# A change to a kernel

A Trainium2 kernel in raw Bass. Each change is traced through the code before it is run; then its result is given, and at the end why.

## The inputs

From the reference program:

~~~python
kernel_name = 'mk_gnn_resnorm_d1_gnn_r8_62d724'
~~~

The reference program's inputs, by name, type and shape:

~~~text
x: float32 [8192, 256]
src: int32 [131072]
dst: int32 [131072]
edge_attr_64: float32 [131072, 64]
L0_gnn_w_e: float32 [64, 256]
L0_gnn_b_e: float32 [256]
L0_gnn_w1: float32 [256, 256]
L0_gnn_b1: float32 [256]
L0_gnn_w2: float32 [256, 256]
L0_gnn_b2: float32 [256]
L0_gnn_bn1_g: float32 [256]
L0_gnn_bn1_b: float32 [256]
L0_gnn_in_w: float32 [768, 256]
L0_gnn_in_b: float32 [768]
L0_gnn_out_w: float32 [256, 256]
L0_gnn_out_b: float32 [256]
L0_gnn_bn2_g: float32 [256]
L0_gnn_bn2_b: float32 [256]
L0_gnn_m_w1: float32 [256, 512]
L0_gnn_m_b1: float32 [512]
L0_gnn_m_w2: float32 [512, 256]
L0_gnn_m_b2: float32 [256]
L0_gnn_bn3_g: float32 [256]
L0_gnn_bn3_b: float32 [256]
~~~

## The kernel

This version passes the check below. Parts that the changes do not touch are left out, as marked.

~~~python
from contextlib import ExitStack
import concourse.bass as bass
from concourse import mybir
fp32 = mybir.dt.float32
f32r = mybir.dt.float32r
i32 = mybir.dt.int32
ALU = mybir.AluOpType
ACT = mybir.ActivationFunctionType
AX = mybir.AxisListType
N, C, E, ED = 8192, 256, 131072, 64
H, NPG = 4, 32
DH = C // H
CC = C // 128
P = 128
TG = 8
GE = TG * P
NG = E // GE
PG = TG // 2
NP = NG * PG
IT = 32
GI = NG // IT
PI = GI * PG
NB = N // IT
NX = 8
NEA = 3
AHEAD = 3
SLACK = 2
BN_SCALE = 1.0 / (1.0 + 1e-5) ** 0.5
LN_EPS = 1e-5
PER = N // NG
V_INB, V_B1, V_B2, V_G1, V_A1, V_OB, V_G2, V_A2, V_MB1, V_MB2, V_G3, V_A3 = (
    0, 6, 8, 10, 12, 14, 16, 18, 20, 24, 26, 28)
NV = 30
NODE_STEPS = 14
LAST_START = 4 * (NG - 1) + 11
NODE_START = [PI * (j + 1) + 14 for j in range(IT - 1)] + [LAST_START]
SLOTS = LAST_START + NODE_STEPS
def nodes_in(slot):
    return [(j, slot - at) for j, at in enumerate(NODE_START) if 0 <= slot - at < NODE_STEPS]
class Kept:
    pass
def gnn_layer(nc, t, out):
    k = Kept()
    k.t, k.out = t, out
    k.sum_dram = nc.dram_tensor("sum_dram", (N, C), fp32, kind="Internal").ap()
    k.oT_dram = nc.dram_tensor("oT_dram", (IT, P, CC, NB), fp32, kind="Internal").ap()
    with ExitStack() as ctx:
        def sb(name, shape, dt=fp32):
            return ctx.enter_context(nc.sbuf_tensor(name, shape, dt))
        k.bank = [ctx.enter_context(nc.psum_tensor(f"bank{n}", [P, 512], fp32)) for n in range(8)]
        k.EA, k.G, k.X = k.bank[0:3], k.bank[3:5], k.bank[5:8]
# ... lines 52 to 54 left out
        k.vecT = sb("vecT", [P, NV])
        k.s12 = sb("s12", [P, 8])
        k.c0, k.c3, k.mb1 = sb("c0", [P, CC]), sb("c3", [P, CC]), sb("mb1", [P, 4])
# ... lines 58 to 67 left out
        k.iwT, k.owT = sb("iwT", [P, CC, 3 * C]), sb("owT", [P, CC, C])
# ... lines 69 to 76 left out
        k.xT = sb("xT", [P, 3, CC, NB])
        k.qT, k.kT = sb("qT", [P, CC, NB]), sb("kT", [P, CC, NB])
        k.vn = sb("vn", [P, 2, C])
# ... lines 80 to 82 left out
        k.on = sb("on", [P, 2 * C])
        k.oT = sb("oT", [P, 2, CC, NB])
        k.h1, k.o, k.z = sb("h1", [P, CC, NB]), sb("o", [P, CC, NB]), sb("z", [P, CC, NB])
        k.h2 = sb("h2", [P, 4, NB])
# ... lines 87 to 92 left out
def program(nc, k):
    t, EA, G, X = k.t, k.EA, k.G, k.X
    aggT, ident, vecT, s12 = k.aggT, k.ident, k.vecT, k.s12
    xg, ea, mh, ml, onehot = k.xg, k.ea, k.mh, k.ml, k.onehot
    with ExitStack() as ctx:
        def sem(name):
            return ctx.enter_context(nc.semaphore(name))
# ... lines 100 to 108 left out
        s_bias = sem("s_biases_made")
# ... lines 110 to 117 left out
        s_q, s_qc, s_kk, s_kc, s_v, s_vc = (sem(n) for n in (
            "s_q", "s_q_copied", "s_k", "s_k_copied", "s_v", "s_v_copied"))
        s_sc, s_dif, s_exp, s_prob, s_soft = (sem(n) for n in (
            "s_scores", "s_scores_shifted", "s_exp", "s_probs", "s_softmax_chain"))
        s_av, s_on, s_oT, s_oc = (sem(n) for n in ("s_o", "s_o_copied", "s_o_transposed",
                                                   "s_oT_copied"))
        s_ost = [sem(f"s_oT_stored_{n}") for n in range(2)]
        s_p1, s_h1, s_p2, s_o, s_z = (sem(n) for n in ("s_w1_product", "s_h1", "s_w2_product",
                                                       "s_out_made", "s_z"))
        s_p3, s_h2, s_p4 = sem("s_m1_product"), sem("s_h2"), sem("s_m2_product")
        s_xn = [sem(f"s_x_rows_{n}") for n in range(2)]
        s_r, s_st, s_mv, s_log, s_root, s_rs, s_y = (sem(n) for n in (
            "s_row", "s_stats", "s_variance", "s_log_variance", "s_root", "s_rstd_chain", "s_y"))
# ... lines 131 to 137 left out
        def _(sp):
            def load_ea(n):
                if n >= NEA:
                    sp.wait_ge(s_prod, 2 * (n - NEA) + 2)
                sp.dma_start(ea[:, n % NEA, :], t["ea"][n, :, :]).then_inc(s_ea[n % NEA], 16)
            def load_xT(i):
                if i >= 3:
                    sp.wait_ge(s_o, i - 2)
                    sp.wait_ge(s_v, i - 2)
                sp.dma_start(k.xT[:, i % 3, :, :], t["xT"][i, :, :, :]).then_inc(s_xT[i % 3], 16)
            def preload(i):
                if i >= 2:
                    sp.wait_ge(s_pre[i % 2], 16 * (i // 2))
                sp.dma_start(aggT[:, :, i * NB:(i + 1) * NB],
                             t["xT"][i, :, :, :]).then_inc(s_pre[i % 2], 16)
            sp.dma_start(k.srcs[:, 0:8 * TG], t["srcs"][:, 0:8 * TG]).then_inc(s_src, 16)
            sp.dma_start(k.dst_g[:, :], t["dst_g"]).then_inc(s_dstg, 16)
# ... lines 155 to 161 left out
            for slot in range(SLOTS):
                i, p = slot // PI, slot % PI
                if slot % PG == 2 and slot // PG + 2 < NG:
                    load_ea(slot // PG + 2)
                if p == 4 and 1 <= i <= IT:
                    sp.wait_ge(s_oc, i)
                    sp.dma_start(k.oT_dram[i - 1, :, :, :], k.oT[:, (i - 1) % 2, :, :]
                                 ).then_inc(s_ost[(i - 1) % 2], 16)
                if p == 6 and i + AHEAD < IT:
                    preload(i + AHEAD)
                if p == 12 and i + 1 < IT:
                    load_xT(i + 1)
                for j, step in nodes_in(slot):
                    if step == 4:
                        if j >= 2:
                            sp.wait_ge(s_r, j - 1)
                        sp.dma_start(k.xn[:, j % 2, :, :], x_blocks[j, :, :, :]
                                     ).then_inc(s_xn[j % 2], 16)
                    if step == 13:
                        sp.wait_ge(s_y, j + 1)
                        sp.dma_start(out_blocks[j, :, :, :], k.y[:, j % 2, :, :]
                                     ).then_inc(s_out[j % 2], 16)
            def stored():
                for n in range(2):
                    sp.wait_ge(s_out[n], 16 * (IT // 2))
                    sp.wait_ge(s_ost[n], 16 * (IT // 2))
            with sp.If(sp.value_load(k.bad_i[0:1, 0:1], min_val=0, max_val=1) > 0):
                stored()
# ... lines 190 to 220 left out
        def _(act):
            nc.scalar.preload_act_table_set("natural_log_exp_and_others")
            act.dma_start(k.we[:, :], t["we"]).then_inc(s_we, 16)
            act.dma_start(k.be_raw[:, :, :], t["be"]).then_inc(s_be, 16)
            act.dma_start(vecT[:, :], t["vec"]).then_inc(s_vec, 16)
            act.dma_start(k.iwT[:, :, :], t["in_w"]).then_inc(s_in, 16)
            act.dma_start(k.gammas[:, :, :], t["gammas"]).then_inc(s_gam, 16)
            act.dma_start(k.owT[:, :, :], t["out_w"]).then_inc(s_ow, 16)
# ... lines 229 to 232 left out
            def seed(q):
                act.wait_ge(s_xg[q % NX], 32 * (q // NX + 1))
                if q >= 3:
                    act.wait_ge(s_ml, q - 2)
                else:
                    act.wait_ge(s_set, 1)
                nc.scalar.copy(EA[q % 3][:, :], xg[:, q % NX, :]).then_inc(s_seed, 1)
            def high(q):
                act.wait_ge(s_prod, q // 2 + 1)
                if q >= 4:
                    act.wait_ge(s_seg, q - 3)
                nc.scalar.activation(mh[:, q % 4, :], EA[q % 3][:, :], ACT.Relu
                                     ).then_inc(s_mh, 1)
            def copy_agg(n):
                act.wait_ge(s_seg, 4 * n + 4)
                if n >= 1:
                    act.wait_ge(s_aggT, n)
                nc.scalar.copy(k.agg[:, :], G[n % 2][:, 0:C]).then_inc(s_agg, 1)
            def biased(to, of, bias, func):
                for c in range(CC):
                    ins = nc.scalar.activation(to[:, c, :], of[:, c * NB:(c + 1) * NB], func,
                                               bias=bias[:, c:c + 1])
                return ins
            def attention(i, p):
                if p == 9:
                    act.wait_ge(s_q, i + 1)
                    if i >= 1:
                        act.wait_ge(s_sc, i)
                    biased(k.qT, X[1], vecT[:, V_INB:V_INB + 2], ACT.Identity).then_inc(s_qc, 1)
                if p == 10:
                    act.wait_ge(s_kk, i + 1)
                    biased(k.kT, X[0], vecT[:, V_INB + 2:V_INB + 4], ACT.Identity
                           ).then_inc(s_kc, 1)
                if p == 11:
                    act.wait_ge(s_v, i + 1)
                    if i >= 1:
                        act.wait_ge(s_av, i)
                    nc.scalar.copy(k.vn[:, :, :].rearrange("p b c -> p (b c)"), X[2][:, :]
                                   ).then_inc(s_vc, 1)
                if p == 13:
                    act.wait_ge(s_dif, i + 1)
                    nc.scalar.activation(k.ex[:, :, :], k.dif[:, :, :], ACT.Exp,
                                         scale=DH ** -0.5).then_inc(s_exp, 1)
                if p == PI:
                    act.wait_ge(s_av, i + 1)
                    if i >= 1:
                        act.wait_ge(s_oT, i)
                    nc.scalar.copy(k.on[:, :], X[0][:, :]).then_inc(s_on, 1)
                if p == PI + 2:
                    act.wait_ge(s_oT, i + 1)
                    if i >= 2:
                        act.wait_ge(s_p2, i - 1)
                        act.wait_ge(s_ost[i % 2], 16 * (i // 2))
                    nc.scalar.copy(k.oT[:, i % 2, :, :].rearrange("p c n -> p (c n)"), X[0][:, :]
                                   ).then_inc(s_oc, 1)
            def node(j, step):
                A, B = (X[2], X[1]) if j < IT - 1 else (EA[0], EA[1])
                if step == 1:
                    act.wait_ge(s_p1, j + 1)
                    if j >= 1:
                        act.wait_ge(s_p2, j)
                    biased(k.h1, A, vecT[:, V_B1:V_B1 + 2], ACT.Relu).then_inc(s_h1, 1)
                if step == 5:
                    act.wait_ge(s_o, j + 1)
                    if j >= 1:
                        act.wait_ge(s_p4, j)
                    else:
                        act.wait_ge(s_bias, 1)
                    for c in range(CC):
                        ins = nc.scalar.activation(k.z[:, c, :], k.o[:, c, :], ACT.Identity,
                                                   bias=k.c3[:, c:c + 1], scale=s12[:, 4 + c:5 + c])
                    ins.then_inc(s_z, 1)
                if step in (6, 7):
                    half = step - 6
                    act.wait_ge(s_p3, 2 * j + half + 1)
                    if j >= 1:
                        act.wait_ge(s_p4, j)
                    biased(k.h2[:, 2 * half:2 * half + 2, :], (A, B)[half],
                           k.mb1[:, 2 * half:2 * half + 2], ACT.Relu).then_inc(s_h2, 1)
                if step == 12:
                    act.wait_ge(s_mv, j + 1)
                    if j >= 1:
                        act.wait_ge(s_rs, 3 * j)
                    nc.scalar.activation(k.logv[:, :], k.mv[:, :, 1], ACT.Ln, bias=k.eps[:, 0:1]
                                         ).then_inc(s_log, 1)
                    act.wait_ge(s_log, j + 1)
                    nc.scalar.activation(k.root[:, :], k.logv[:, :], ACT.Exp, scale=-0.5
                                         ).then_inc(s_root, 1)
            for slot in range(SLOTS):
                i, p = slot // PI, slot % PI
                if slot % 2 == 0 and slot < NP:
                    seed(slot)
                if 2 <= slot < NP + 2:
# ... lines 326 to 340 left out
        def _(dve):
            made = [0]
            def step_of(ins):
                ins.then_inc(s_own, 1)
                made[0] += 1
            def settle():
                dve.wait_ge(s_own, made[0])
# ... lines 348 to 389 left out
            def weights(slot):
# ... lines 391 to 406 left out
                if slot == 4:
# ... lines 408 to 411 left out
                    nc.vector.tensor_tensor(k.fold[:, :], s12[:, 2:4], vecT[:, V_OB:V_OB + 2],
                                            ALU.mult)
                    step_of(nc.vector.tensor_tensor(k.c3[:, :], vecT[:, V_A1:V_A1 + 2],
                                                    vecT[:, V_A2:V_A2 + 2], ALU.add))
                    settle()
                    step_of(nc.vector.tensor_tensor(k.c0[:, :], k.c0[:, :], k.fold[:, :], ALU.add))
                    settle()
                    step_of(nc.vector.tensor_tensor(k.c0[:, :], k.c0[:, :], k.c3[:, :], ALU.add))
                if slot == 5:
                    settle()
                    dve.wait_ge(s_fold, 1)
                    nc.vector.tensor_tensor(k.c0[:, :], k.c0[:, :], X[1][:, 0:2], ALU.add
                                            ).then_inc(s_c0, 1)
                    dve.wait_ge(s_c0, 1)
                    step_of(nc.vector.tensor_tensor(k.c3[:, :], k.c0[:, :],
                                                    vecT[:, V_MB2:V_MB2 + 2], ALU.add))
                    settle()
                    step_of(nc.vector.tensor_tensor(k.c3[:, :], k.c3[:, :], s12[:, 4:6], ALU.mult))
                    settle()
                    nc.vector.tensor_tensor(k.c3[:, :], k.c3[:, :], vecT[:, V_A3:V_A3 + 2],
                                            ALU.add)
                if slot == 6:
                    dve.wait_ge(s_mc, 1)
                    nc.vector.tensor_tensor(k.mb1[:, :], X[1][:, 4:8], vecT[:, V_MB1:V_MB1 + 4],
                                            ALU.add).then_inc(s_bias, 1)
            def low(q):
                dve.wait_ge(s_mh, q + 1)
                nc.vector.scalar_tensor_tensor(ml[:, q % 4, :], EA[q % 3][:, :], 0.0,
                                               mh[:, q % 4, :].bitcast(fp32), ALU.max,
                                               ALU.subtract).then_inc(s_ml, 1)
            def make_onehot(n):
                if n >= 2:
                    dve.wait_ge(s_seg, 4 * (n - 1))
                nc.vector.tensor_tensor(
                    onehot[:, n % 2, :, :],
                    G[n % 2][:, 2 * P:3 * P].unsqueeze(1).to_broadcast([P, TG, P]),
                    k.rel[:, n, :].unsqueeze(2).to_broadcast([P, TG, P]),
                    ALU.is_equal).then_inc(s_hot, 1)
            def add_agg(n):
                at = nc.vector.value_load(k.base_i[0:1, n:n + 1], min_val=0, max_val=N - P)
                dve.wait_ge(s_aggT, n + 1)
                if n >= 1:
                    dve.wait_ge(s_added, n)
                ahead = min(n // GI + AHEAD, IT)
                dve.wait_ge(s_pre[0], 16 * ((ahead + 1) // 2))
                dve.wait_ge(s_pre[1], 16 * (ahead // 2))
                window = aggT[:, :, bass.ds(at, P)]
                nc.vector.tensor_tensor(window,
                                        G[n % 2][:, 0:C].rearrange("p (c n) -> p c n", n=P),
                                        window, ALU.add).then_inc(s_added, 1)
            def attention(i, p):
                scores = [X[n][:, 0:H * NPG].rearrange("p (h n) -> p h n", n=NPG)
                          for n in range(2)]
                if p == 12:
                    dve.wait_ge(s_sc, i + 1)
                    for n in range(2):
                        ins = nc.vector.tensor_reduce(k.mx[:, H * n:H * n + H], scores[n],
                                                      AX.X, ALU.max)
                    ins.then_inc(s_soft, 1)
                    dve.wait_ge(s_soft, 4 * i + 1)
                    for n in range(2):
                        ins = nc.vector.tensor_tensor(
                            k.dif[:, H * n:H * n + H, :], scores[n],
                            k.mx[:, H * n:H * n + H].unsqueeze(2).to_broadcast([P, H, NPG]),
                            ALU.subtract)
                    ins.then_inc(s_dif, 1)
                if p == 14:
                    dve.wait_ge(s_exp, i + 1)
                    nc.vector.tensor_reduce(k.sm[:, :], k.ex[:, :, :], AX.X, ALU.add
                                            ).then_inc(s_soft, 1)
                    dve.wait_ge(s_soft, 4 * i + 2)
                    nc.vector.reciprocal(k.rs[:, :], k.sm[:, :]).then_inc(s_soft, 1)
                    dve.wait_ge(s_soft, 4 * i + 3)
                    nc.vector.tensor_tensor(k.prob[:, :, :], k.ex[:, :, :],
                                            k.rs[:, :].unsqueeze(2).to_broadcast([P, 2 * H, NPG]),
                                            ALU.mult).then_inc(s_soft, 1)
                    dve.wait_ge(s_soft, 4 * i + 4)
                    if i >= 1:
                        dve.wait_ge(s_av, i)
                    nc.vector.transpose(k.probT[:, :, :].rearrange("p h n -> p (h n)"),
                                        k.prob[:, :, :].rearrange("p h n -> p (h n)")
                                        ).then_inc(s_prob, 1)
            def node(j, step):
                A, B = (X[2], X[1]) if j < IT - 1 else (EA[0], EA[1])
                if step == 4:
                    dve.wait_ge(s_p2, j + 1)
                    if j >= 1:
                        dve.wait_ge(s_p3, 2 * j)
                        dve.wait_ge(s_z, j)
                    for c in range(CC):
                        ins = nc.vector.scalar_tensor_tensor(
                            k.o[:, c, :], k.xT[:, j % 3, c, :], s12[:, 6 + c:7 + c],
                            B[:, c * NB:(c + 1) * NB], ALU.mult, ALU.add)
                    ins.then_inc(s_o, 1)
                if step == 10:
                    dve.wait_ge(s_p4, j + 1)
                    dve.wait_ge(s_xn[j % 2], 16 * (j // 2 + 1))
                    if j >= 1:
                        dve.wait_ge(s_y, j)
                    nc.vector.tensor_tensor(k.r[:, :, :].rearrange("p b c -> p (b c)"), A[:, :],
                                            k.xn[:, j % 2, :, :].rearrange("p b c -> p (b c)"),
                                            ALU.add).then_inc(s_r, 1)
                if step == 11:
                    dve.wait_ge(s_r, j + 1)
                    for b in range(2):
                        ins = nc.vector.bn_stats(k.stats[:, b, :], k.r[:, b, :])
                    ins.then_inc(s_st, 1)
                    dve.wait_ge(s_st, j + 1)
                    for b in range(2):
                        ins = nc.vector.bn_aggr(k.mv[:, b, :], k.stats[:, b, :])
                    ins.then_inc(s_mv, 1)
                if step == 13:
                    var = k.mv[:, :, 1]
                    dve.wait_ge(s_root, j + 1)
                    nc.vector.scalar_tensor_tensor(k.fix[:, :], k.root[:, :], -0.5, k.root[:, :],
                                                   ALU.mult, ALU.mult).then_inc(s_rs, 1)
                    dve.wait_ge(s_rs, 3 * j + 1)
                    nc.vector.scalar_tensor_tensor(k.fix[:, :], var, LN_EPS, k.fix[:, :],
                                                   ALU.add, ALU.mult).then_inc(s_rs, 1)
                    dve.wait_ge(s_rs, 3 * j + 2)
                    nc.vector.scalar_tensor_tensor(k.rstd[:, :], k.fix[:, :], 1.5, k.root[:, :],
                                                   ALU.add, ALU.mult).then_inc(s_rs, 1)
                    dve.wait_ge(s_rs, 3 * j + 3)
                    if j >= 2:
                        dve.wait_ge(s_out[j % 2], 16 * (j // 2))
                    for b in range(2):
                        ins = nc.vector.tensor_scalar(k.y[:, j % 2, b, :], k.r[:, b, :],
                                                      k.mv[:, b, 0:1], k.rstd[:, b:b + 1],
                                                      ALU.subtract, ALU.mult)
                    ins.then_inc(s_y, 1)
# ... lines 542 to 561 left out
        def _(pe):
            def product(to, blocks, stationary, moving, start=True, stop=True):
                for c in range(blocks):
                    ins = nc.tensor.matmul(to, stationary(c), moving(c),
                                           start=start and c == 0, stop=stop and c == blocks - 1)
                return ins
# ... lines 568 to 596 left out
            def sum_pair(q):
                n, j = q // PG, q % PG
                if j == 0:
                    pe.wait_ge(s_hot, n + 1)
                pe.wait_ge(s_ml, q + 1)
                for two in range(2):
                    for half in (mh, ml):
                        ins = nc.tensor.matmul(G[n % 2][:, 0:C], onehot[:, n % 2, 2 * j + two, :],
                                               half[:, q % 4, two * C:(two + 1) * C],
                                               start=j == 0 and two == 0 and half is mh,
                                               stop=j == PG - 1 and two == 1 and half is ml)
                ins.then_inc(s_seg, 1)
            def transpose_agg(n):
                pe.wait_ge(s_agg, n + 1)
                for c in range(CC):
                    ins = nc.tensor.transpose(G[n % 2][:, c * P:(c + 1) * P],
                                              k.agg[:, c * P:(c + 1) * P], ident[:, :])
                ins.then_inc(s_aggT, 1)
            def weights(slot):
                if slot == 4:
                    pe.wait_ge(s_scaled, 1)
                    pe.wait_ge(s_vec, 16)
                    for b in range(CC):
                        ins = product(X[1][:, b:b + 1], CC,
                                      lambda c: k.owT[:, c, b * P:(b + 1) * P],
                                      lambda c: vecT[:, V_INB + 4 + c:V_INB + 5 + c])
                    ins.then_inc(s_fold, 1)
                if slot == 6:
                    pe.wait_ge(s_c0, 1)
                    pe.wait_ge(s_m1, 16)
                    for b in range(4):
                        ins = product(X[1][:, 4 + b:5 + b], CC,
                                      lambda c: k.m1[:, c, b * P:(b + 1) * P],
                                      lambda c: k.c0[:, c:c + 1])
                    ins.then_inc(s_mc, 1)
            def attention(i, p):
                xT = k.xT[:, i % 3, :, :]
                if p in (8, 9):
                    n = p - 8
                    if n == 0:
                        pe.wait_ge(s_xT[i % 3], 16 * (i // 3 + 1))
                        if i == 0:
                            pe.wait_ge(s_in, 16)
                            pe.wait_ge(s_bias, 1)
                        if i >= 2:
                            pe.wait_ge(s_h2, 2 * (i - 1))
                    elif i >= 1:
                        pe.wait_ge(s_oc, i)
                    for b in range(CC):
                        o = n * C + b * P
                        ins = product((X[1], X[0])[n][:, b * NB:(b + 1) * NB], CC,
                                      lambda c: k.iwT[:, c, o:o + P], lambda c: xT[:, c, :])
                    ins.then_inc((s_q, s_kk)[n], 1)
                if p == 10:
                    if i >= 2:
                        pe.wait_ge(s_r, i - 1)
                    for b in range(2):
                        ins = product(X[2][:, b * C:(b + 1) * C], CC,
                                      lambda c: xT[:, c, b * P:(b + 1) * P],
                                      lambda c: k.iwT[:, c, 2 * C:3 * C])
                    ins.then_inc(s_v, 1)
                if p == 11:
                    pe.wait_ge(s_qc, i + 1)
                    pe.wait_ge(s_kc, i + 1)
                    for b in range(2):
                        for h in range(H):
                            at, c = DH * (h % 2), h // 2
                            col = (2 * b + c) * NPG
                            for n in range(4):
                                o = b * P + n * NPG
                                ins = nc.tensor.matmul(
                                    X[h % 2][n * NPG:(n + 1) * NPG, col:col + NPG],
                                    k.qT[at:at + DH, c, o:o + NPG], k.kT[at:at + DH, c, o:o + NPG],
                                    start=True, stop=True)
                    ins.then_inc(s_sc, 1)
                if p == 15:
                    pe.wait_ge(s_prob, i + 1)
                    pe.wait_ge(s_vc, i + 1)
                    for b in range(2):
                        for h in range(H):
                            for n in range(4):
                                r = slice(n * NPG, (n + 1) * NPG)
                                ins = nc.tensor.matmul(
                                    X[0][r, b * C + h * DH:b * C + (h + 1) * DH],
                                    k.probT[r, H * (h % 2) + 2 * b + h // 2, :],
                                    k.vn[r, b, h * DH:(h + 1) * DH], start=True, stop=True)
                    ins.then_inc(s_av, 1)
                if p == PI + 1:
                    pe.wait_ge(s_on, i + 1)
                    for c in range(CC):
                        for b in range(2):
                            ins = nc.tensor.transpose(
                                X[0][:, c * NB + b * P:c * NB + (b + 1) * P],
                                k.on[:, b * C + c * P:b * C + (c + 1) * P], ident[:, :])
                    ins.then_inc(s_oT, 1)
            def node(j, step):
                A, B = (X[2], X[1]) if j < IT - 1 else (EA[0], EA[1])
                if step == 0:
                    pe.wait_ge(s_added, min(GI * (j + 1) + SLACK, NG))
                    if j == 0:
                        pe.wait_ge(s_w1, 16)
                    if j < IT - 1:
                        pe.wait_ge(s_vc, j + 2)
                    else:
                        pe.wait_ge(s_ml, NP)
                    for b in range(CC):
                        ins = product(A[:, b * NB:(b + 1) * NB], CC,
                                      lambda c: k.w1[:, c, b * P:(b + 1) * P],
                                      lambda c: aggT[:, c, j * NB:(j + 1) * NB])
                    ins.then_inc(s_p1, 1)
                if step in (2, 3):
                    b = step - 2
                    if b == 0:
                        pe.wait_ge(s_oc, j + 1)
                        pe.wait_ge(s_h1, j + 1)
                        if j < IT - 1:
                            pe.wait_ge(s_dif, j + 2)
                    to = B[:, b * NB:(b + 1) * NB]
                    product(to, CC, lambda c: k.owT[:, c, b * P:(b + 1) * P],
                            lambda c: k.oT[:, j % 2, c, :], stop=False)
                    ins = product(to, CC, lambda c: k.w2[:, c, b * P:(b + 1) * P],
                                  lambda c: k.h1[:, c, :], start=False)
                    if b == 1:
                        ins.then_inc(s_p2, 1)
                if step in (5, 6):
                    half = step - 5
                    pe.wait_ge(s_o, j + 1)
                    for b in range(2):
                        col = (2 * half + b) * P
                        ins = product((A, B)[half][:, b * NB:(b + 1) * NB], CC,
                                      lambda c: k.m1[:, c, col:col + P], lambda c: k.o[:, c, :])
                    ins.then_inc(s_p3, 1)
                if step in (8, 9):
                    b = step - 8
                    if b == 0:
                        pe.wait_ge(s_h2, 2 * j + 2)
                        pe.wait_ge(s_z, j + 1)
                    row = slice(b * P, (b + 1) * P)
                    to = A[:, b * C:(b + 1) * C]
                    product(to, 4, lambda c: k.h2[:, c, row], lambda c: k.m2[:, c, :], stop=False)
                    for c in range(CC):
                        ins = nc.tensor.matmul(to[:, c * P:(c + 1) * P], k.z[:, c, row],
                                               ident[:, :], start=False, stop=c == CC - 1)
                    if b == 1:
                        ins.then_inc(s_p4, 1)
            for slot in range(SLOTS):
                i, p = slot // PI, slot % PI
                if 3 <= slot < NP + 3:
                    sum_pair(slot - 3)
# ... lines 746 to 760 left out
class General:
    TILES, BLOCKS = E // P, N // P
# ... lines 763 to 774 left out
        self.p3, self.h2, self.p4, self.norm, self.y, self.out = (sem(n) for n in (
            "s_g_m1", "s_g_h2", "s_g_m2", "s_g_norm", "s_g_y", "s_g_stored"))
        self.log, self.root = sem("s_g_log"), sem("s_g_root")
    @staticmethod
    def buffers(k):
        b = Kept()
        rows = k.xg
        b.rows_x, b.rows_s, b.msg = rows[:, 0, 0:C], rows[:, 0, C:2 * C], rows[:, 1, 0:C]
        b.block_rows, b.we = rows[:, 1, C:2 * C], rows[:, 2, 0:C]
        b.same, b.same_low = rows[:, 2, C:C + P], rows[:, 2, C + P:C + 2 * P]
        b.below, b.feat, b.featT = rows[:, 3, 0:P], rows[:, 3, P:P + ED], rows[:, 3, 2 * P:3 * P]
        b.dst_f, b.to_f, b.earlier = (rows[:, 4, n:n + 1] for n in range(3))
        b.src_i, b.dst_i, b.to_i = (k.dst_g[:, n:n + 1] for n in range(3))
        return b
def general_sync(nc, k, g, sp):
# ... lines 790 to 799 left out
        for to, of in ((b.src_i, t["src"]), (b.dst_i, t["dst"])):
# ... lines 801 to 809 left out
    with sp.Fori(0, IT) as j:
# ... lines 811 to 818 left out
        sp.dma_start(out_blocks[bass.ds(j, 1), :, :, :].rearrange("a p b c -> (a p) b c"),
                     k.y[:, 0, :, :]).then_inc(g.out, 16)
    sp.wait_ge(g.out, 16 * IT + 16)
def general_pool(nc, k, g, pool):
    b, t = General.buffers(k), k.t
# ... lines 824 to 843 left out
def general_scalar(nc, k, g, act):
    b, X = General.buffers(k), k.X
    with act.Fori(0, g.TILES) as n:
        act.wait_ge(g.T, n + 1)
        nc.scalar.copy(b.featT[0:ED, :], k.bank[0][0:ED, 0:P]).then_inc(g.featT, 1)
    with act.Fori(0, IT) as j:
        act.wait_ge(g.p1, j + 1)
# ... lines 851 to 860 left out
        for c in range(4):
            ins = nc.scalar.activation(k.h2[:, c, :], X[c // 2][:, c % 2 * NB:(c % 2 + 1) * NB],
                                       ACT.Relu, bias=k.mb1[:, c:c + 1])
        ins.then_inc(g.h2, 1)
        act.wait_ge(g.norm, 6 * j + 3)
        nc.scalar.activation(k.logv[:, :], k.mv[:, :, 1], ACT.Ln, bias=k.eps[:, 0:1]
# ... lines 867 to 869 left out
def general_vector(nc, k, g, dve):
    b, X, bank = General.buffers(k), k.X, k.bank
# ... lines 872 to 875 left out
    with dve.Fori(0, g.TILES) as n:
# ... lines 877 to 883 left out
        dve.wait_ge(g.chain, 4 * n + 1)
        nc.vector.tensor_tensor(b.same_low, b.same, b.below, ALU.mult).then_inc(g.chain, 1)
        dve.wait_ge(g.chain, 4 * n + 2)
        nc.vector.tensor_reduce(b.earlier, b.same_low, AX.X, ALU.max).then_inc(g.chain, 1)
# ... lines 888 to 893 left out
        dve.wait_ge(g.x, 16 * n + 16)
        nc.vector.tensor_tensor(b.msg, bank[2][:, 0:C], b.rows_x, ALU.add).then_inc(g.msg, 1)
        dve.wait_ge(g.msg, 2 * n + 1)
        nc.vector.tensor_scalar(b.msg, b.msg, 0.0, None, ALU.max).then_inc(g.msg, 1)
        dve.wait_ge(g.sum, n + 1)
        dve.wait_ge(g.rows, 16 * n + 16)
        nc.vector.tensor_tensor(b.rows_s, bank[3][:, 0:C], b.rows_s, ALU.add).then_inc(g.new, 1)
    dve.sem_inc(g.placed, 1)
    with dve.Fori(0, g.BLOCKS) as n:
# ... lines 903 to 907 left out
    with dve.Fori(0, IT) as j:
# ... lines 909 to 931 left out
        nc.vector.scalar_tensor_tensor(k.fix[:, :], k.root[:, :], -0.5, k.root[:, :], ALU.mult,
                                       ALU.mult).then_inc(g.norm, 1)
        dve.wait_ge(g.norm, 6 * j + 4)
        nc.vector.scalar_tensor_tensor(k.fix[:, :], var, LN_EPS, k.fix[:, :], ALU.add, ALU.mult
                                       ).then_inc(g.norm, 1)
        dve.wait_ge(g.norm, 6 * j + 5)
        nc.vector.scalar_tensor_tensor(k.rstd[:, :], k.fix[:, :], 1.5, k.root[:, :], ALU.add,
                                       ALU.mult).then_inc(g.norm, 1)
        dve.wait_ge(g.norm, 6 * j + 6)
        for n in range(2):
# ... lines 942 to 944 left out
def general_tensor(nc, k, g, pe):
    b, X, bank, ident = General.buffers(k), k.X, k.bank, k.ident
# ... lines 947 to 957 left out
    with pe.Fori(0, g.BLOCKS) as n:
# ... lines 959 to 963 left out
        ins.then_inc(g.blockT, 1)
    def product(to, blocks, stationary, moving, start=True, stop=True):
        for c in range(blocks):
            ins = nc.tensor.matmul(to, stationary(c), moving(c), start=start and c == 0,
                                   stop=stop and c == blocks - 1)
        return ins
    pe.wait_ge(g.placed, g.BLOCKS + 1)
    with pe.Fori(0, IT) as j:
# ... lines 972 to 992 left out
        ins.then_inc(g.p3, 1)
        pe.wait_ge(g.h2, j + 1)
        pe.wait_ge(g.z, j + 1)
        pe.sem_inc(g.turn, 1)
# ... lines 997 to 1004 left out
def kernel(**inputs):
# ... lines 1006 to 1009 left out
    def w(name):
        return np.asarray(inputs["L0_gnn_" + name])
    def by_row(a):
        return a.reshape(-1, P, a.shape[-1]).transpose(1, 0, 2)
# ... lines 1014 to 1033 left out
    for name, a in laid.items():
        a = np.ascontiguousarray(a)
        arrays[f"in_{name}_dram"] = a
        t[name] = nc.dram_tensor(f"in_{name}_dram", a.shape, _mybir.dt.from_np(a.dtype),
                                 kind="ExternalInput").ap()
    out = nc.dram_tensor("out_0_dram", (N, C), fp32, kind="ExternalOutput").ap()
# ... lines 1040 to 1043 left out
~~~

## The check

Each version is built for the chip and then run in the instruction-level simulator with its race detector on. The run must end, and the outputs must be finite and agree with the reference within bounds. A version can fail by a data race, a semaphore race, a deadlock, NaN or inf, wrong values, a read of memory that it has not written, or a refusal by the build. The simulator fills memory that was never written with NaN and refuses most reads of bytes that still belong to an earlier tile.

## Change 1, to the kernel above

~~~diff
--- before.py
+++ after.py
@@ -31,9 +31,9 @@
 V_INB, V_B1, V_B2, V_G1, V_A1, V_OB, V_G2, V_A2, V_MB1, V_MB2, V_G3, V_A3 = (
     0, 6, 8, 10, 12, 14, 16, 18, 20, 24, 26, 28)
 NV = 30
-NODE_STEPS = 14
+NODE_STEPS = 20
 LAST_START = 4 * (NG - 1) + 11
-NODE_START = [PI * (j + 1) + 14 for j in range(IT - 1)] + [LAST_START]
+NODE_START = [PI * (j + 2) for j in range(IT - 1)] + [LAST_START]
 SLOTS = LAST_START + NODE_STEPS
 def nodes_in(slot):
     return [(j, slot - at) for j, at in enumerate(NODE_START) if 0 <= slot - at < NODE_STEPS]
@@ -163,7 +163,7 @@
                 i, p = slot // PI, slot % PI
                 if slot % PG == 2 and slot // PG + 2 < NG:
                     load_ea(slot // PG + 2)
-                if p == 4 and 1 <= i <= IT:
+                if p == 3 and 1 <= i <= IT:
                     sp.wait_ge(s_oc, i)
                     sp.dma_start(k.oT_dram[i - 1, :, :, :], k.oT[:, (i - 1) % 2, :, :]
                                  ).then_inc(s_ost[(i - 1) % 2], 16)
@@ -172,12 +172,12 @@
                 if p == 12 and i + 1 < IT:
                     load_xT(i + 1)
                 for j, step in nodes_in(slot):
-                    if step == 4:
+                    if step == 5:
                         if j >= 2:
                             sp.wait_ge(s_r, j - 1)
                         sp.dma_start(k.xn[:, j % 2, :, :], x_blocks[j, :, :, :]
                                      ).then_inc(s_xn[j % 2], 16)
-                    if step == 13:
+                    if step == 19:
                         sp.wait_ge(s_y, j + 1)
                         sp.dma_start(out_blocks[j, :, :, :], k.y[:, j % 2, :, :]
                                      ).then_inc(s_out[j % 2], 16)
@@ -254,45 +254,45 @@
                                                bias=bias[:, c:c + 1])
                 return ins
             def attention(i, p):
-                if p == 9:
+                if p == 3:
                     act.wait_ge(s_q, i + 1)
                     if i >= 1:
                         act.wait_ge(s_sc, i)
                     biased(k.qT, X[1], vecT[:, V_INB:V_INB + 2], ACT.Identity).then_inc(s_qc, 1)
-                if p == 10:
+                if p == 7:
                     act.wait_ge(s_kk, i + 1)
                     biased(k.kT, X[0], vecT[:, V_INB + 2:V_INB + 4], ACT.Identity
                            ).then_inc(s_kc, 1)
-                if p == 11:
+                if p == 12:
                     act.wait_ge(s_v, i + 1)
                     if i >= 1:
                         act.wait_ge(s_av, i)
                     nc.scalar.copy(k.vn[:, :, :].rearrange("p b c -> p (b c)"), X[2][:, :]
                                    ).then_inc(s_vc, 1)
-                if p == 13:
+                if p == 10:
                     act.wait_ge(s_dif, i + 1)
                     nc.scalar.activation(k.ex[:, :, :], k.dif[:, :, :], ACT.Exp,
                                          scale=DH ** -0.5).then_inc(s_exp, 1)
-                if p == PI:
+                if p == 14:
                     act.wait_ge(s_av, i + 1)
                     if i >= 1:
                         act.wait_ge(s_oT, i)
-                    nc.scalar.copy(k.on[:, :], X[0][:, :]).then_inc(s_on, 1)
-                if p == PI + 2:
+                    nc.scalar.copy(k.on[:, :], X[1][:, :]).then_inc(s_on, 1)
+                if p == PI:
                     act.wait_ge(s_oT, i + 1)
                     if i >= 2:
                         act.wait_ge(s_p2, i - 1)
                         act.wait_ge(s_ost[i % 2], 16 * (i // 2))
-                    nc.scalar.copy(k.oT[:, i % 2, :, :].rearrange("p c n -> p (c n)"), X[0][:, :]
+                    nc.scalar.copy(k.oT[:, i % 2, :, :].rearrange("p c n -> p (c n)"), X[1][:, :]
                                    ).then_inc(s_oc, 1)
             def node(j, step):
-                A, B = (X[2], X[1]) if j < IT - 1 else (EA[0], EA[1])
+                A, B, D = X if j < IT - 1 else EA
                 if step == 1:
                     act.wait_ge(s_p1, j + 1)
                     if j >= 1:
                         act.wait_ge(s_p2, j)
                     biased(k.h1, A, vecT[:, V_B1:V_B1 + 2], ACT.Relu).then_inc(s_h1, 1)
-                if step == 5:
+                if step == 6:
                     act.wait_ge(s_o, j + 1)
                     if j >= 1:
                         act.wait_ge(s_p4, j)
@@ -302,14 +302,14 @@
                         ins = nc.scalar.activation(k.z[:, c, :], k.o[:, c, :], ACT.Identity,
                                                    bias=k.c3[:, c:c + 1], scale=s12[:, 4 + c:5 + c])
                     ins.then_inc(s_z, 1)
-                if step in (6, 7):
-                    half = step - 6
+                if step in (8, 10):
+                    half = step // 2 - 4
                     act.wait_ge(s_p3, 2 * j + half + 1)
                     if j >= 1:
                         act.wait_ge(s_p4, j)
-                    biased(k.h2[:, 2 * half:2 * half + 2, :], (A, B)[half],
+                    biased(k.h2[:, 2 * half:2 * half + 2, :], B,
                            k.mb1[:, 2 * half:2 * half + 2], ACT.Relu).then_inc(s_h2, 1)
-                if step == 12:
+                if step == 17:
                     act.wait_ge(s_mv, j + 1)
                     if j >= 1:
                         act.wait_ge(s_rs, 3 * j)
@@ -420,7 +420,7 @@
                 if slot == 5:
                     settle()
                     dve.wait_ge(s_fold, 1)
-                    nc.vector.tensor_tensor(k.c0[:, :], k.c0[:, :], X[1][:, 0:2], ALU.add
+                    nc.vector.tensor_tensor(k.c0[:, :], k.c0[:, :], X[2][:, 0:2], ALU.add
                                             ).then_inc(s_c0, 1)
                     dve.wait_ge(s_c0, 1)
                     step_of(nc.vector.tensor_tensor(k.c3[:, :], k.c0[:, :],
@@ -432,7 +432,7 @@
                                             ALU.add)
                 if slot == 6:
                     dve.wait_ge(s_mc, 1)
-                    nc.vector.tensor_tensor(k.mb1[:, :], X[1][:, 4:8], vecT[:, V_MB1:V_MB1 + 4],
+                    nc.vector.tensor_tensor(k.mb1[:, :], X[2][:, 4:8], vecT[:, V_MB1:V_MB1 + 4],
                                             ALU.add).then_inc(s_bias, 1)
             def low(q):
                 dve.wait_ge(s_mh, q + 1)
@@ -461,8 +461,8 @@
                                         window, ALU.add).then_inc(s_added, 1)
             def attention(i, p):
                 scores = [X[n][:, 0:H * NPG].rearrange("p (h n) -> p h n", n=NPG)
-                          for n in range(2)]
-                if p == 12:
+                          for n in (0, 2)]
+                if p == 9:
                     dve.wait_ge(s_sc, i + 1)
                     for n in range(2):
                         ins = nc.vector.tensor_reduce(k.mx[:, H * n:H * n + H], scores[n],
@@ -475,7 +475,7 @@
                             k.mx[:, H * n:H * n + H].unsqueeze(2).to_broadcast([P, H, NPG]),
                             ALU.subtract)
                     ins.then_inc(s_dif, 1)
-                if p == 14:
+                if p == 11:
                     dve.wait_ge(s_exp, i + 1)
                     nc.vector.tensor_reduce(k.sm[:, :], k.ex[:, :, :], AX.X, ALU.add
                                             ).then_inc(s_soft, 1)
@@ -492,8 +492,8 @@
                                         k.prob[:, :, :].rearrange("p h n -> p (h n)")
                                         ).then_inc(s_prob, 1)
             def node(j, step):
-                A, B = (X[2], X[1]) if j < IT - 1 else (EA[0], EA[1])
-                if step == 4:
+                A, B, D = X if j < IT - 1 else EA
+                if step == 5:
                     dve.wait_ge(s_p2, j + 1)
                     if j >= 1:
                         dve.wait_ge(s_p3, 2 * j)
@@ -501,17 +501,17 @@
                     for c in range(CC):
                         ins = nc.vector.scalar_tensor_tensor(
                             k.o[:, c, :], k.xT[:, j % 3, c, :], s12[:, 6 + c:7 + c],
-                            B[:, c * NB:(c + 1) * NB], ALU.mult, ALU.add)
+                            D[:, c * NB:(c + 1) * NB], ALU.mult, ALU.add)
                     ins.then_inc(s_o, 1)
-                if step == 10:
+                if step == 15:
                     dve.wait_ge(s_p4, j + 1)
                     dve.wait_ge(s_xn[j % 2], 16 * (j // 2 + 1))
                     if j >= 1:
                         dve.wait_ge(s_y, j)
-                    nc.vector.tensor_tensor(k.r[:, :, :].rearrange("p b c -> p (b c)"), A[:, :],
+                    nc.vector.tensor_tensor(k.r[:, :, :].rearrange("p b c -> p (b c)"), D[:, :],
                                             k.xn[:, j % 2, :, :].rearrange("p b c -> p (b c)"),
                                             ALU.add).then_inc(s_r, 1)
-                if step == 11:
+                if step == 16:
                     dve.wait_ge(s_r, j + 1)
                     for b in range(2):
                         ins = nc.vector.bn_stats(k.stats[:, b, :], k.r[:, b, :])
@@ -520,7 +520,7 @@
                     for b in range(2):
                         ins = nc.vector.bn_aggr(k.mv[:, b, :], k.stats[:, b, :])
                     ins.then_inc(s_mv, 1)
-                if step == 13:
+                if step == 18:
                     var = k.mv[:, :, 1]
                     dve.wait_ge(s_root, j + 1)
                     nc.vector.scalar_tensor_tensor(k.fix[:, :], k.root[:, :], -0.5, k.root[:, :],
@@ -617,7 +617,7 @@
                     pe.wait_ge(s_scaled, 1)
                     pe.wait_ge(s_vec, 16)
                     for b in range(CC):
-                        ins = product(X[1][:, b:b + 1], CC,
+                        ins = product(X[2][:, b:b + 1], CC,
                                       lambda c: k.owT[:, c, b * P:(b + 1) * P],
                                       lambda c: vecT[:, V_INB + 4 + c:V_INB + 5 + c])
                     ins.then_inc(s_fold, 1)
@@ -625,39 +625,43 @@
                     pe.wait_ge(s_c0, 1)
                     pe.wait_ge(s_m1, 16)
                     for b in range(4):
-                        ins = product(X[1][:, 4 + b:5 + b], CC,
+                        ins = product(X[2][:, 4 + b:5 + b], CC,
                                       lambda c: k.m1[:, c, b * P:(b + 1) * P],
                                       lambda c: k.c0[:, c:c + 1])
                     ins.then_inc(s_mc, 1)
             def attention(i, p):
                 xT = k.xT[:, i % 3, :, :]
-                if p in (8, 9):
-                    n = p - 8
-                    if n == 0:
+                if p in (1, 2, 5, 6):
+                    n, b = p // 4, (p - 1) % 2
+                    if p == 1:
                         pe.wait_ge(s_xT[i % 3], 16 * (i // 3 + 1))
                         if i == 0:
                             pe.wait_ge(s_in, 16)
-                            pe.wait_ge(s_bias, 1)
-                        if i >= 2:
-                            pe.wait_ge(s_h2, 2 * (i - 1))
-                    elif i >= 1:
-                        pe.wait_ge(s_oc, i)
-                    for b in range(CC):
-                        o = n * C + b * P
-                        ins = product((X[1], X[0])[n][:, b * NB:(b + 1) * NB], CC,
-                                      lambda c: k.iwT[:, c, o:o + P], lambda c: xT[:, c, :])
-                    ins.then_inc((s_q, s_kk)[n], 1)
-                if p == 10:
-                    if i >= 2:
-                        pe.wait_ge(s_r, i - 1)
-                    for b in range(2):
-                        ins = product(X[2][:, b * C:(b + 1) * C], CC,
-                                      lambda c: xT[:, c, b * P:(b + 1) * P],
-                                      lambda c: k.iwT[:, c, 2 * C:3 * C])
-                    ins.then_inc(s_v, 1)
-                if p == 11:
+                        else:
+                            pe.wait_ge(s_oc, i)
+                    if p == 5 and i >= 2:
+                        pe.wait_ge(s_h1, i - 1)
+                    o = n * C + b * P
+                    ins = product((X[1], X[0])[n][:, b * NB:(b + 1) * NB], CC,
+                                  lambda c: k.iwT[:, c, o:o + P], lambda c: xT[:, c, :])
+                    if b == 1:
+                        ins.then_inc((s_q, s_kk)[n], 1)
+                if p in (10, 11):
+                    b = p - 10
+                    if b == 0:
+                        pe.wait_ge(s_dif, i + 1)
+                    ins = product(X[0][:, b * C:(b + 1) * C], CC,
+                                  lambda c: xT[:, c, b * P:(b + 1) * P],
+                                  lambda c: k.iwT[:, c, 2 * C:3 * C])
+                    if b == 1:
+                        ins.then_inc(s_v, 1)
+                if p == 8:
                     pe.wait_ge(s_qc, i + 1)
                     pe.wait_ge(s_kc, i + 1)
+                    if i == 0:
+                        pe.wait_ge(s_bias, 1)
+                    if i >= 2:
+                        pe.wait_ge(s_o, i - 1)
                     for b in range(2):
                         for h in range(H):
                             at, c = DH * (h % 2), h // 2
@@ -665,32 +669,34 @@
                             for n in range(4):
                                 o = b * P + n * NPG
                                 ins = nc.tensor.matmul(
-                                    X[h % 2][n * NPG:(n + 1) * NPG, col:col + NPG],
+                                    X[2 * (h % 2)][n * NPG:(n + 1) * NPG, col:col + NPG],
                                     k.qT[at:at + DH, c, o:o + NPG], k.kT[at:at + DH, c, o:o + NPG],
                                     start=True, stop=True)
                     ins.then_inc(s_sc, 1)
-                if p == 15:
+                if p == 13:
                     pe.wait_ge(s_prob, i + 1)
                     pe.wait_ge(s_vc, i + 1)
+                    if i >= 2:
+                        pe.wait_ge(s_h2, 2 * (i - 1))
                     for b in range(2):
                         for h in range(H):
                             for n in range(4):
                                 r = slice(n * NPG, (n + 1) * NPG)
                                 ins = nc.tensor.matmul(
-                                    X[0][r, b * C + h * DH:b * C + (h + 1) * DH],
+                                    X[1][r, b * C + h * DH:b * C + (h + 1) * DH],
                                     k.probT[r, H * (h % 2) + 2 * b + h // 2, :],
                                     k.vn[r, b, h * DH:(h + 1) * DH], start=True, stop=True)
                     ins.then_inc(s_av, 1)
-                if p == PI + 1:
+                if p == 15:
                     pe.wait_ge(s_on, i + 1)
                     for c in range(CC):
                         for b in range(2):
                             ins = nc.tensor.transpose(
-                                X[0][:, c * NB + b * P:c * NB + (b + 1) * P],
+                                X[1][:, c * NB + b * P:c * NB + (b + 1) * P],
                                 k.on[:, b * C + c * P:b * C + (c + 1) * P], ident[:, :])
                     ins.then_inc(s_oT, 1)
             def node(j, step):
-                A, B = (X[2], X[1]) if j < IT - 1 else (EA[0], EA[1])
+                A, B, D = X if j < IT - 1 else EA
                 if step == 0:
                     pe.wait_ge(s_added, min(GI * (j + 1) + SLACK, NG))
                     if j == 0:
@@ -704,35 +710,43 @@
                                       lambda c: k.w1[:, c, b * P:(b + 1) * P],
                                       lambda c: aggT[:, c, j * NB:(j + 1) * NB])
                     ins.then_inc(s_p1, 1)
-                if step in (2, 3):
-                    b = step - 2
+                if step in (3, 4):
+                    b = step - 3
                     if b == 0:
                         pe.wait_ge(s_oc, j + 1)
                         pe.wait_ge(s_h1, j + 1)
+                        if 1 <= j < IT - 1:
+                            pe.wait_ge(s_r, j)
                         if j < IT - 1:
                             pe.wait_ge(s_dif, j + 2)
-                    to = B[:, b * NB:(b + 1) * NB]
+                    to = D[:, b * NB:(b + 1) * NB]
                     product(to, CC, lambda c: k.owT[:, c, b * P:(b + 1) * P],
                             lambda c: k.oT[:, j % 2, c, :], stop=False)
                     ins = product(to, CC, lambda c: k.w2[:, c, b * P:(b + 1) * P],
                                   lambda c: k.h1[:, c, :], start=False)
                     if b == 1:
                         ins.then_inc(s_p2, 1)
-                if step in (5, 6):
-                    half = step - 5
+                if step in (7, 9):
+                    half = step // 2 - 3
                     pe.wait_ge(s_o, j + 1)
+                    if half == 0 and j + 2 < IT:
+                        pe.wait_ge(s_qc, j + 3)
+                    if half == 1:
+                        pe.wait_ge(s_h2, 2 * j + 1)
                     for b in range(2):
                         col = (2 * half + b) * P
-                        ins = product((A, B)[half][:, b * NB:(b + 1) * NB], CC,
+                        ins = product(B[:, b * NB:(b + 1) * NB], CC,
                                       lambda c: k.m1[:, c, col:col + P], lambda c: k.o[:, c, :])
                     ins.then_inc(s_p3, 1)
-                if step in (8, 9):
-                    b = step - 8
+                if step in (12, 14):
+                    b = step // 2 - 6
                     if b == 0:
+                        if j + 2 < IT:
+                            pe.wait_ge(s_dif, j + 3)
                         pe.wait_ge(s_h2, 2 * j + 2)
                         pe.wait_ge(s_z, j + 1)
                     row = slice(b * P, (b + 1) * P)
-                    to = A[:, b * C:(b + 1) * C]
+                    to = D[:, b * C:(b + 1) * C]
                     product(to, 4, lambda c: k.h2[:, c, row], lambda c: k.m2[:, c, :], stop=False)
                     for c in range(CC):
                         ins = nc.tensor.matmul(to[:, c * P:(c + 1) * P], k.z[:, c, row],
~~~

### Trace

1. The hunks, in diff order.
 - Constants: `NODE_STEPS` 14→20; `NODE_START[j]` becomes 16(j+2), so node 0 starts at slot 32, node 30 at 512 and node 31 at 519; `SLOTS` 533→539.
 - SP: oT store at p 3, xn load at step 5, output store at step 19.
 - ACT attention: p 3 (q), 7 (k), 10 (exp), 12 (v, X[2] as before), 14 (`k.on`, from X[1]), 16 (`k.oT`, from X[1]). The v copy is an unchanged line reading `X[2][:, :]`.
 - ACT node: steps 1, 6, 8/10, 17; `A, B, D = X` or `EA`; both h2 halves read B.
 - DVE: weights read X[2]; scores in X[0], X[2]; attention at p 9, 11; node steps 5, 15, 16, 18, with D read at 5 and 15.
 - PE: weights into X[2]; Q into X[1] at p 1-2, K into X[0] at 5-6, scores at 8, V into X[0] at 10-11, AV into X[1] at 13, transposes into X[1] at 15; node steps 0, 3/4, 7/9, 12/14 into A, D, B, D.

2. The v copy needs care, since PE changes the V product's bank. After the change PE writes `product(X[0][:, b * C:(b + 1) * C], CC,` at p 10 and 11 and increments `s_v`. ACT at p 12 waits `s_v` and runs `nc.scalar.copy(k.vn[:, :, :].rearrange("p b c -> p (b c)"), X[2][:, :]`. In the diff that line is a context line: only `p == 11` became `p == 12`. Does anything put V into X[2]? The printed X[2] writers are weights (slots 4, 6), the odd-head scores (p 8), and D of the node (steps 3/4, 12/14). None writes V. So vn receives whatever X[2] holds.

3. Attention 0, by hand. X[2] has had weight products in columns 0:2 and 4:8, then scores at p 8: `col = (2 * b + c) * NPG` reaches 96, so columns 0:128 are written. Columns 128:512 have no printed writer by slot 12: node 0's D product first comes at slot 35. The copy spans all 512 columns. Unless an omitted preamble line writes the bank, this reads PSUM never written, which the simulator fills with NaN.

4. Is that read ordered? For i=0, the scores' writer is PE p 8, before the `s_v` increment in PE order, and `s_v` is awaited by ACT. PE next writes X[2] for node 0 at slot 35, whose step 0 waited `s_vc` ≥ 2. So the i=0 copy has no race around it. DVE reads X[2] at p 9 and increments `s_dif`; PE p 10 waits `s_dif` ≥ 1 before V, so the ACT read follows the DVE read too: no bank conflict there.

5. A middle trip, i=2 with j=0: node step 12 at slot 44 writes D=X[2] (`to = D[:, b * C:(b + 1) * C]`) in the slot where ACT copies X[2]. PE step 12 waits `s_dif` ≥ 3, `s_h2` ≥ 2, `s_z` ≥ 1; none follows the v copy, which is issued at ACT slot 44 after h2 at slot 42. ACT waits only `s_v` ≥ 3 and `s_av` ≥ 2. So the PE write and ACT read of X[2] are unordered: a PSUM bank conflict from i=2 onwards. The Trainium skill's PSUM page says that engines touching one bank and quadrant together collide, with no arbitration.

6. Which comes first? The i=0 copy is at slot 12, the conflict at slot 44. If columns 128:512 are unwritten, the slot-12 read is met first. No printed earlier line fills X[2]: weights write six columns only, and the seeds write EA. The omitted PE lines might set every bank, but nothing printed says so.

7. An earlier candidate: ACT at slot 3 reads `vecT[:, V_INB:V_INB + 2]`. PE's `s_q` at slot 2 now precedes its `pe.wait_ge(s_vec, 16)` at slot 4; formerly q came after `s_bias`. Does ACT learn of `s_vec` otherwise? A seed for q=3 waits `s_ml` ≥ 1, and DVE may have waited for vecT before that, in lines left out. This stays open: possible, not shown.

8. The other banks. X[0]: the step 0 write waits `s_vc` ≥ j+2, K waits `s_h1` ≥ i-1, scores wait `s_kc`, V waits `s_dif`. The next step 0 no longer protects a real reader, because V in X[0] has none. X[1]: Q waits `s_oc` ≥ i, step 7 waits `s_qc` ≥ j+3, step 9 waits `s_h2` ≥ 2j+1, AV waits `s_h2` ≥ 2(i-1). For j=30 the `s_qc` wait is absent, but `s_h1` ≥ 31 comes from ACT slot 513, behind the oT copy of slot 512 in a strict FIFO. Closed.

9. X[2] elsewhere: step 3 waits `s_r` ≥ j and `s_dif` ≥ j+2; scores wait `s_o` ≥ i-1. Closed, apart from the ACT copy.

10. Deadlock, at the tail: ACT node 31 step 6 (slot 525) waits `s_p4` ≥ 31 from PE slot 526. PE reaches it with `s_h2` 62 (ACT 522), `s_z` 31 (ACT 518) and `s_h1` 32 (ACT 520), so no cycle forms. In the steady state each of these attention waits points to an earlier slot: exp p 10 after dif p 9, prob p 11, AV p 13, on p 14, transposes p 15, oT p 16. Closed.

11. A recheck of step 2 is due, as the whole finding hangs on one unchanged line. PE's V target is `X[0]` on the added lines, `s_v` follows it, and the vn copy is the only consumer of `s_v` in ACT; its operand is `X[2]` on a context line. The mismatch stands. Even with a filled bank, vn would hold scores or node products rather than V, and AV would be wrong.

12. Weighing. Certain on every schedule: the v copy reads the wrong bank, so the values cannot be right. Met first: at slot 12 of attention 0 it reads 384 columns of X[2] that no printed line has written. Next: the X[2] conflict between PE step 12 and the ACT copy at slot 44. The slot-3 vecT read is possible only. The forecast is failure at the read of unwritten PSUM, with the race as the main alternative if the first read were let through.

Verdict before the run: it reads memory that it has not written, or goes out of bounds (chance of passing: 3 in 100).

### Result

The version read memory that it had not written, or went out of bounds.

~~~text
RuntimeError: Attempt to read data for psum tensor bank7 (id: 8) accessed memory that's partially uninitialized
~~~

## Trying a fix

Steps 2 and 3 found this fault: `bank7` in the message is `X[2]`, the last bank of `k.bank[5:8]`, read whole by the `k.vn` copy while V goes to `X[0]`. The repair is to make that copy read `X[0]`; no other printed reader of a product that the change moved kept its old bank.

~~~diff
--- before.py
+++ after.py
@@ -268,5 +268,5 @@
                     if i >= 1:
                         act.wait_ge(s_av, i)
-                    nc.scalar.copy(k.vn[:, :, :].rearrange("p b c -> p (b c)"), X[2][:, :]
+                    nc.scalar.copy(k.vn[:, :, :].rearrange("p b c -> p (b c)"), X[0][:, :]
                                    ).then_inc(s_vc, 1)
                 if p == 10:
~~~

The V products fill all 512 columns of `X[0]` before `s_v` rises. Node step 0 waits `s_vc` at j+2 before overwriting them, and AV waits `s_vc` at i+1, which covers the next K. The copy also leaves `X[2]`, so its conflict with node step 12 goes. The remaining risk is the earlier `vecT` read in slot 3, whose ordering may rest on left-out lines; it weighs little, since the run got past its data. Chance of passing: 88 in 100.

The patched version passed the check.

The run confirms that V, read from `X[0]`, gives correct values and that the waits in place satisfy the check with that reader; it was not run on a chip. The patch cures the fault and gives up no wait, overlap or part of the change. The run passed with the slot-3 `vecT` read in the same order, though left-out lines may be what orders it.

## Why change 1 failed

The check's rule decides: a version can fail by a read of memory that it has not written. Before the change V went to X[2] over all 512 columns, and `act.wait_ge(s_v, i + 1)` stood before the copy, so the same line was right there. That wait still orders the copy after V, but it cannot make the copy read V's bank.

A chip would give wrong values (not run): vn would get leftovers instead of V. The Trainium skill's PSUM page says contents persist between kernels of one process. From attention 2 the copy could also collide with PE's D product in X[2].

The trace in hindsight. Steps 2 and 3 decided it.

Step 4 is false where it says "PE next writes X[2] for node 0 at slot 35". Attention 1's scores write X[2] at slot 24; PE had waited `s_vc` ≥ 1 at slot 13, so the step's ordering conclusion survives.

Step 5's race is absent from the patched version, since the copy no longer reads X[2]; the failing run never reached it. Step 7's doubt about vecT is settled for the simulator only: the patched version has the same order.

Step 8's closure for node 30 rests on ACT finishing in queue order; the patched version adds no wait there, and the check accepted it. Step 3 rested on left-out lines not filling X[2], which the failing run bears out.

To carry over. When a change moves a product to another PSUM bank, check every reader of that product, including diff context lines where only the slot around them is edited, and confirm that it reads the new bank over columns already written. The waits on the product's semaphore help to find the readers, though a wait may serve another purpose, as SP's wait on `s_v` before it reloads `k.xT` does.
